# A change to a kernel

A Trainium2 kernel in raw Bass. Each change is traced through the code before it is run; then its result is given, and at the end why.

## The inputs

From the reference program:

~~~python
kernel_name = 'mk_decoder_postln_d1_seqx_r8_b52e7f'
~~~

The reference program's inputs, by name, type and shape:

~~~text
x: float32 [8, 256, 128]
ctx_1024: float32 [8, 256, 128]
L0_attn_Wq: float32 [128, 128]
L0_attn_bq: float32 [128]
L0_attn_Wk: float32 [128, 128]
L0_attn_bk: float32 [128]
L0_attn_Wv: float32 [128, 128]
L0_attn_bv: float32 [128]
L0_attn_Wo: float32 [128, 128]
L0_attn_bo: float32 [128]
L0_xattn_Wq: float32 [128, 128]
L0_xattn_bq: float32 [128]
L0_xattn_Wk: float32 [128, 128]
L0_xattn_bk: float32 [128]
L0_xattn_Wv: float32 [128, 128]
L0_xattn_bv: float32 [128]
L0_xattn_Wo: float32 [128, 128]
L0_xattn_bo: float32 [128]
L0_ffn_wqkv: float32 [2, 128, 1536]
L0_ffn_q_scale: float32 [2, 64]
L0_ffn_k_scale: float32 [2, 64]
L0_ffn_wo: float32 [2, 512, 128]
L0_ffn_ln_g: float32 [2, 128]
L0_ffn_ln_b: float32 [2, 128]
L0_ffn_w1: float32 [2, 128, 682]
L0_ffn_b1: float32 [2, 682]
L0_ffn_w2: float32 [2, 341, 128]
L0_ffn_b2: float32 [2, 128]
~~~

## The kernel

This version passes the check below. Parts that the changes do not touch are left out, as marked.

~~~python
from contextlib import ExitStack
import concourse.bass as bass
from concourse import mybir
F32 = mybir.dt.float32
F32R = mybir.dt.float32r
BF16 = mybir.dt.bfloat16
ALU = mybir.AluOpType
ACT = mybir.ActivationFunctionType
AX = mybir.AxisListType
P = 128
B = 8
T = 256
NT = T // P
H = 16
HD = 8
G = H // 4
EPS = 1e-5
STAGES = ("self", "cross", "ffn")
SM_SCALE = float(1.0 / (HD ** 0.5))
def ds(start, size):
    return bass.ds(start, size)
class Shared:
    pass
def apart(eng, sh):
    eng.sem_inc(sh.passed, 1)
class AttnMisc:
    FULL = ["xT", "oT1", "v", "mT1", "cT", "wo", "oT0", "mT0"]
    FIRST = {-1: ["xT", "v", "mT0"], 0: ["xT", "v", "mT1", "oT0", "mT0"],
             B - 1: ["oT1", "mT1", "cT", "wo", "oT0"], B: ["oT1", "cT", "wo"]}
    @classmethod
    def before(cls, step, use):
        if isinstance(step, int) and step in cls.FIRST:
            base = {-1: 0, 0: 3, B - 1: 8 * (B - 1), B: 8 * (B - 1) + 5}[step]
            return base + cls.FIRST[step].index(use)
        return step * 8 + cls.FULL.index(use)
def attention_stage(nc, sh, name, causal, dram, x_dram, ctx_dram):
    Wq, Wk, Wv, Wo, bq, bk, bv, bo = dram
    cross = ctx_dram is not None
    ctx = ExitStack()
    with ctx:
        def sb(what, shape, dt=F32):
            return ctx.enter_context(nc.sbuf_tensor(f"{name}_{what}", shape, dt))
        def sem(what):
            return sh.stack.enter_context(nc.semaphore(f"{name}_{what}"))
        w_raw = sb("w_raw", [P, 4, P])
        wT = sb("wT", [P, 4, P])
        wS = sb("wS", [P, 2, G, 4, 32])
        brow = sb("brow", [1, 2, H, HD])
        bS = sb("bS", [1, 2, G, 4, 32])
        selrow = sb("selrow", [1, 2, 4, 32])
        cols = sb("cols", [P, 2, G + 1])
        cols_s = sb("cols_s", [P, 2, G])
        bvB = sb("bvB", [P, P])
        boB = sb("boB", [P, P])
        x_in = sb("x_in", [P, 2, NT, P])
        c_in = sb("c_in", [P, 2, NT, P]) if cross else x_in
        xT = sb("xT", [P, 2, T])
        cT = sb("cT", [P, 2, T]) if cross else xT
        x_res = sb("x_res", [P, 2, NT, P])
        low = sb("low", [P, 2, T])
        qs = sb("qs", [P, 2, G, T], F32R)
# ... lines 62 to 68 stand in the diff
        rden = sb("rden", [P, 2, NT, 2, 4])
        ctxn = sb("ctxn", [P, NT, P])
        ctxT = sb("ctxT", [P, T])
        y = sb("y", [P, NT, P])
        stats = sb("stats", [P, NT, 6])
        mv = sb("mv", [P, NT, 2])
        lnv = sb("lnv", [P, NT])
        rstd = sb("rstd", [P, NT])
        bank = sh.bank
        S, TB, O, PR, MISC = bank[0:2], bank[2:4], bank[4:6], bank[6], bank[7]
        loaded = sem("loaded")
        prep_pe = sem("prep_pe")
        prep_dve = sem("prep_dve")
        prep_pool = sem("prep_pool")
        cleared = sem("cleared")
        x_loaded = [sem("x_loaded0"), sem("x_loaded1")]
        c_loaded = [sem("c_loaded0"), sem("c_loaded1")] if cross else x_loaded
# ... lines 86 to 92 left out
        s_done = sem("s_done")
        max_done = sem("max_done")
        mhi_ready = sem("mhi_ready")
        msp_ready = sem("msp_ready")
        st_done = sem("st_done")
        exp_done = sem("exp_done")
        pv_done = sem("pv_done")
        o_out = sem("o_out")
# ... lines 101 to 108 left out
        before = AttnMisc.before
        def wait(eng, s, value):
            if not isinstance(value, int) or value > 0:
                eng.wait_ge(s, value)
        def misc_begin(eng, step, use):
            wait(eng, misc_free, before(step, use))
        def misc_filled(eng, step, use):
            eng.wait_ge(misc_done, before(step, use) + 1)
        def misc_read(eng, step, use):
            eng.wait_ge(misc_free, before(step, use) + 1)
        def steps(eng, body, last_step=True):
# ... lines 120 to 126 left out
        def has_front(step):
            return not isinstance(step, int) or step < B - 1
        def has_mid(step):
            return not isinstance(step, int) or 0 <= step < B
        def has_tail(step):
            return not isinstance(step, int) or step > 0
        block = ctx.enter_context(nc.Block())
        @block.sync
        def _(eng):
# ... lines 136 to 141 left out
            def load(n, ring):
                if not (isinstance(n, int) and n < 2):
                    misc_read(eng, n - 3, "xT")
# ... lines 145 to 159 left out
        def _(eng):
            eng.memset(va[:], 0.0).then_inc(prep_pool, 1)
            eng.wait_ge(prep_pool, 1)
            eng.memset(va[:, :, :, :, HD:HD + 1], 1.0).then_inc(prep_pool, 1)
            eng.memset(msp[:], 0.0).then_inc(prep_pool, 1)
            eng.wait_ge(loaded, 128)
            def batch(n, ring):
                if cross:
                    if not (isinstance(n, int) and n < 2):
                        misc_read(eng, n - 3, "xT")
# ... lines 170 to 175 left out
                if not (isinstance(n, int) and n < 2):
                    misc_read(eng, n - 1, "wo")
# ... lines 178 to 186 left out
        def _(eng):
# ... lines 188 to 192 left out
            for n in range(2):
# ... lines 194 to 197 left out
                mm = eng.matmul(PR[:, n * 8 + G:n * 8 + G + 1],
                                selrow[0:1, n, :, :].rearrange("p j c -> p (j c)"), sh.one[0:1, 0:1],
                                start=True, stop=True)
            mm.then_inc(prep_pe, 1)
            eng.wait_ge(prep_dve, 2)
            eng.wait_ge(prep_pool, 3)
            def in_transposes(n, ring):
                misc_begin(eng, n - 1, "xT")
                if cross:
                    eng.wait_ge(x_copied, n + 1)
                half = n // 2 if isinstance(n, int) else (n - ring) // 2
                eng.wait_ge(c_loaded[ring], half * 16 + 16)
                for t in range(NT):
                    tr = eng.transpose(MISC[:, t * P:t * P + P], x_in[:, ring, t, :], sh.ident[:, :])
                if cross:
                    for t in range(NT):
                        tr = eng.transpose(MISC[:, T + t * P:T + t * P + P], c_in[:, ring, t, :], sh.ident[:, :])
                tr.then_inc(misc_done, 1)
            def project(n, ring, k):
                gp, which = k // 2, k % 2
                if k == 0:
                    misc_read(eng, n - 1, "xT")
                wait(eng, proj_out, n * 4 + k)
                src = xT if which == 0 else cT
                for gi in range(2):
                    mm = eng.matmul(PR[:, gi * T:gi * T + T],
                                    wS[:, which, 2 * gp + gi, :, :].rearrange("p j c -> p (j c)"),
# ... lines 225 to 272 stand in the diff
                use = f"mT{gp}"
                misc_begin(eng, step, use)
                eng.wait_ge(msp_ready, n * 2 + gp + 1)
                for gi in range(2):
                    for t in range(NT):
                        g = 2 * gp + gi
                        tr = eng.transpose(MISC[:, gi * T + t * P:gi * T + t * P + P],
                                           msp[:, ring, t, 4 * g:4 * g + 4, :].rearrange("p h c -> p (h c)"),
                                           sh.ident[:, :])
                tr.then_inc(misc_done, 1)
            def out_transposes(step, n, gp):
                misc_begin(eng, step, f"oT{gp}")
                eng.wait_ge(o_out, n * 2 + gp + 1)
                for t in range(NT):
                    for gi in range(2):
                        tr = eng.transpose(MISC[:, (t * 2 + gi) * P:(t * 2 + gi) * P + P],
                                           o_sb[:, gp, gi, t * P:t * P + P], sh.ident[:, :])
                tr.then_inc(misc_done, 1)
            def step(b, other):
                own = 1 - other
                for slot in range(8):
                    if has_front(b) and slot == 0:
                        in_transposes(b + 1, other)
                    if has_front(b) and slot == 7:
                        max_transposes(b, b + 1, other, 0)
                    if has_mid(b):
                        if slot == 3:
                            max_transposes(b, b, own, 1)
                        scores_T(b, own, slot)
                    if has_tail(b) and slot == 0:
                        values(b - 1, other, 7)
                    if has_mid(b) and slot > 0:
                        values(b, own, slot - 1)
                    if has_front(b) and slot in PARTS:
                        project(b + 1, other, PARTS.index(slot))
                    if has_mid(b) and slot < 2:
                        scores(b, own, slot + 6)
                    if has_front(b) and slot >= 2:
                        scores(b + 1, other, slot - 2)
                    if has_tail(b):
                        if slot == 1:
                            out_transposes(b, b - 1, 1)
                        if slot == 4:
                            misc_begin(eng, b, "cT")
                            eng.wait_ge(ctx_ready, (b - 1) * 4 + 4)
                            for t in range(NT):
                                tr = eng.transpose(MISC[:, t * P:t * P + P], ctxn[:, t, :], sh.ident[:, :])
                            tr.then_inc(misc_done, 1)
                        if slot == 5:
                            misc_begin(eng, b, "wo")
                            for t in range(NT):
                                mm = eng.matmul(MISC[:, t * P:t * P + P], ctxT[:, t * P:t * P + P],
                                                wT[:, 3, :], start=True, stop=True)
                            mm.then_inc(misc_done, 1)
                    if has_front(b) and slot == 2:
                        misc_begin(eng, b, "v")
                        for t in range(NT):
                            mm = eng.matmul(MISC[:, t * P:t * P + P], cT[:, other, t * P:t * P + P],
                                            wT[:, 2, :], start=True, stop=True)
                        mm.then_inc(misc_done, 1)
                    if has_mid(b) and slot == 6:
                        out_transposes(b, b, 0)
            steps(eng, step)
        @block.scalar
        def _(eng):
            eng.preload_act_table_set("natural_log_exp_and_others")
            eng.wait_ge(prep_dve, 3)
            def exps(n, u):
                if u < 2:
# ... lines 342 to 356 stand in the diff
                    if has_front(b) and slot == 0:
                        misc_filled(eng, b, "xT")
                        if cross:
                            eng.activation(cT[:, other, :], MISC[:, T:2 * T], ACT.Copy)
                        eng.activation(xT[:, other, :], MISC[:, 0:T], ACT.Copy).then_inc(misc_free, 1)
                    if has_mid(b):
                        exps(b, slot)
                    if has_tail(b) and slot == 0:
                        evac_out(b - 1, 1)
                    if has_mid(b) and slot == 4:
                        evac_out(b, 0)
                    if has_front(b) and slot in PARTS:
                        k = PARTS.index(slot)
                        gp, which = k // 2, k % 2
                        eng.wait_ge(proj_done, (b + 1) * 4 + k + 1)
                        for gi in range(2):
                            g = 2 * gp + gi
                            hi = eng.activation(low[:, gi, :].bitcast(F32R), PR[:, gi * T:gi * T + T],
                                                ACT.Identity, bias=cols_s[:, which, g:g + 1],
                                                scale=cols[:, which, G:G + 1])
                        hi.then_inc(low_ready, 1)
                    if has_tail(b):
                        if slot == 4:
                            misc_filled(eng, b, "cT")
                            eng.activation(ctxT[:, :], MISC[:, 0:T], ACT.Copy).then_inc(misc_free, 1)
                        if slot == 6:
                            eng.wait_ge(mv_ready, b)
                            eng.activation(lnv[:, :], mv[:, :, 1], ACT.Ln, bias=sh.eps[:, 0:1]).then_inc(ln_ready, 1)
                            eng.wait_ge(ln_ready, b)
                            eng.activation(rstd[:, :], lnv[:, :], ACT.Exp, scale=-0.5).then_inc(rstd_ready, 1)
            steps(eng, step)
        @block.vector
        def _(eng):
# ... lines 390 to 408 left out
            eng.tensor_copy(cols[:, :, :], PR[:, 0:16].rearrange("p (n c) -> p n c", n=2)[:, :, 0:G + 1])\
               .then_inc(prep_dve, 1)
            eng.wait_ge(prep_dve, 2)
            for n in range(2):
                last = eng.tensor_scalar(cols_s[:, n, :], cols[:, n, 0:G], cols[:, n, G:G + 1], None, ALU.mult)
            last.then_inc(prep_dve, 1)
            eng.wait_ge(prep_dve, 3)
            eng.wait_ge(prep_pool, 3)
            def projected(n, ring, k):
                gp, which = k // 2, k % 2
                dst = qs if which == 0 else ks
                eng.wait_ge(low_ready, n * 4 + k + 1)
                for gi in range(2):
                    g = 2 * gp + gi
                    out = eng.scalar_tensor_tensor(out=dst[:, ring, g, :], in0=PR[:, gi * T:gi * T + T],
                                                   scalar=cols[:, which, g:g + 1], in1=low[:, gi, :],
# ... lines 425 to 441 stand in the diff
                eng.wait_ge(mhi_ready, n * 2 + gp + 1)
                eng.tensor_tensor(msp[:, ring, :, hs, 1], negmax[:, ring, :, hs], msp[:, ring, :, hs, 0],
                                  ALU.subtract).then_inc(msp_ready, 1)
            def less_maxima(step, ring, gp):
                misc_filled(eng, step, f"mT{gp}")
                eng.tensor_tensor(qm[:, ring, 2 * gp:2 * gp + 2, :].rearrange("p g q -> p (g q)"), MISC[:, :],
                                  qs[:, ring, 2 * gp:2 * gp + 2, :].rearrange("p g q -> p (g q)").bitcast(F32),
                                  ALU.add).then_inc(misc_free, 1)
            def normalize(step, n, gp):
                misc_filled(eng, step, f"oT{gp}")
                o4 = MISC[:, :].rearrange("p (t g j c) -> p t (g j) c", t=NT, g=2, j=4)
                eng.reciprocal(rden[:, gp, :, :, :].rearrange("p t g j -> p t (g j)"), o4[:, :, :, HD])\
                   .then_inc(rden_ready, 1)
                eng.wait_ge(rden_ready, n * 2 + gp + 1)
                for t in range(NT):
                    out = eng.tensor_tensor(
# ... lines 458 to 463 left out
                eng.sem_inc(misc_free, 1)
            def step(b, other):
                own = 1 - other
                for slot in range(8):
                    if has_front(b) and slot == 7:
                        less_maxima(b, other, 0)
                    if has_mid(b) and slot == 3:
                        less_maxima(b, own, 1)
                    if has_front(b) and slot in PARTS:
                        projected(b + 1, other, PARTS.index(slot))
                    if has_mid(b) and slot < 2:
                        maxima(b, own, slot + 6)
                        if slot == 1:
                            spread_maxima(b, own, 1)
                    if has_front(b) and slot >= 2:
                        maxima(b + 1, other, slot - 2)
                        if slot == 5:
                            spread_maxima(b + 1, other, 0)
                    if has_tail(b):
                        if slot == 1:
                            normalize(b, b - 1, 1)
                        if slot == 5:
                            misc_filled(eng, b, "wo")
                            eng.wait_ge(res_ready, b)
                            eng.tensor_tensor(y[:, :, :], MISC[:, 0:T].rearrange("p (t c) -> p t c", t=NT),
                                              x_res[:, other, :, :], ALU.add).then_inc(misc_free, 1)
                            misc_read(eng, b, "wo")
                            for t in range(NT):
                                st = eng.bn_stats(stats[:, t, :], y[:, t, :])
                            st.then_inc(stats_ready, 1)
                            eng.wait_ge(stats_ready, b)
                            apart(eng, sh)
                            for t in range(NT):
                                ag = eng.bn_aggr(mv[:, t, :], stats[:, t, :])
                            ag.then_inc(mv_ready, 1)
                        if slot == 7:
                            eng.wait_ge(rstd_ready, b)
                            for t in range(NT):
                                out = eng.tensor_scalar(sh.x[:, ds((b - 1) * NT + t, 1), :]
                                                        .rearrange("p a c -> p (a c)"), y[:, t, :],
                                                        mv[:, t, 0:1], rstd[:, t:t + 1],
                                                        ALU.subtract, ALU.mult)
                            out.then_inc(x_ready, 1)
                    if has_front(b) and slot == 2:
                        misc_filled(eng, b, "v")
                        for t in range(NT):
                            out = eng.tensor_tensor(va[:, other, t, :, 0:HD],
                                                    MISC[:, t * P:t * P + P].rearrange("p (h c) -> p h c", c=HD),
                                                    bvB[:, :].rearrange("p (h c) -> p h c", c=HD), ALU.add)
                        out.then_inc(misc_free, 1)
                    if has_mid(b) and slot == 6:
                        normalize(b, b, 0)
            steps(eng, step)
            eng.wait_ge(x_ready, B)
L = 2
FH = 8
FD = 64
INNER = FH * FD
HID = 341
HIDS = [128, 128, HID - 256]
BAND = 192
NORM2 = 2.0 ** 20
START = 1
MIN_NORM2 = 1e-24
class FfnMisc:
    FULL = ["hT", "wo", "xT", "mean", "var"]
    PER_LAYER = 5 * B
    @classmethod
    def before(cls, layer, step, use):
        if isinstance(step, int) and (step <= 0 or step >= B - 1):
            base = {-1: 0, 0: 1, B - 1: 5 * (B - 1) - 3, B: 5 * (B - 1) + 1}[step]
            at = 0 if step <= 0 else cls.FULL.index(use) - 1
            assert at >= 0 and (use == "hT") == (step <= 0)
            return layer * cls.PER_LAYER + (base + at)
        return layer * cls.PER_LAYER + step * 5 + (cls.FULL.index(use) - 3)
def ffn_stage(nc, sh, dram):
    (wqkv_d, qscale_d, kscale_d, wo_d, lng_d, lnb_d, w1_d, b1_d, w2_d, b2_d, rot_d, band_d, band0_d) = dram
    ctx = ExitStack()
    with ctx:
        def sb(what, shape, dt=F32):
            return ctx.enter_context(nc.sbuf_tensor(f"ffn_{what}", shape, dt))
        def sem(what):
            return sh.stack.enter_context(nc.semaphore(f"ffn_{what}"))
# ... lines 547 to 554 left out
        wo = sb("wo", [P, 4, P])
# ... lines 556 to 572 left out
        negmax = sb("negmax", [P, 2, FH, NT])
# ... lines 574 to 576 left out
        probs = sb("probs", [P, 2, P + T])
# ... lines 578 to 589 left out
        PR, NV, S, PT, OT, MISC = sh.bank[0], sh.bank[1], sh.bank[2:4], sh.bank[4], sh.bank[5:7], sh.bank[7]
# ... lines 591 to 609 left out
        s_done = sem("s_done")
        max_done = sem("max_done")
        exp_done = sem("exp_done")
# ... lines 613 to 616 left out
        pv_done = sem("pv_done")
        o_out = sem("o_out")
# ... lines 619 to 630 left out
        counts = [cen2_ready, cen_ready, clip_ready, exp_done, gate_ready, hid_ready, hn_ready, inv_ready, log_ready, max_done, misc_done, misc_free, normed_ready, nv_done, nv_free, o_out, probs_ready, proj_done, pt_done, pt_out, pv_done, qk_ready, rden_ready, res_ready, rstd_ready, s_done, squared, summed, turned_ready, w1_done, w2_done, x_copied, x_ready]
# ... lines 632 to 636 left out
        before = FfnMisc.before
# ... lines 638 to 643 left out
        def misc_read(eng, l, step, use):
            eng.wait_ge(misc_free, START + before(l, step, use) + 1)
# ... lines 646 to 653 left out
        def has_front(step):
            return not isinstance(step, int) or step < B - 1
        def has_mid(step):
            return not isinstance(step, int) or 0 <= step < B
        def has_tail(step):
            return not isinstance(step, int) or step > 0
        CHUNKS = {1: [0], 2: [1], 3: [2], 4: [3], 5: [4], 6: [5], 7: [6, 7]}
        NORMS = {3: 0, 5: 1, 7: 2}
        block = ctx.enter_context(nc.Block())
        @block.sync
        def _(eng):
# ... lines 665 to 667 left out
            with eng.Fori(0, L) as l:
# ... lines 669 to 676 left out
                eng.dma_start(wo[:, :, :], wo_d[ds(l, 1), :, :].rearrange("a (c p) n -> p (a c) n", p=P))\
# ... lines 678 to 699 left out
        def _(eng):
            clears = [(probs[:, :, P:P + 64], 0.0), (ones_mean[:], 1.0 / P), (ones_head[:], 0.0),
# ... lines 702 to 708 left out
            with eng.Fori(0, L) as l:
# ... lines 710 to 728 left out
                def scale(n, ring, i):
# ... lines 730 to 734 left out
                def step(l, b, other):
                    own = 1 - other
                    if has_mid(b):
                        scale(b, own, 2)
                        scale(b, own, 3)
                    for slot in range(8):
                        if has_front(b):
                            if slot == 0:
                                copy_in(b + 1, other)
                            for c in CHUNKS.get(slot, []):
                                add(b + 1, c)
                            if slot == 4:
                                scale(b + 1, other, 0)
                            if slot == 7:
                                scale(b + 1, other, 1)
                        if has_tail(b) and slot == 5:
                            misc_read(eng, l, b, "wo")
# ... lines 752 to 760 left out
        def _(eng):
            eng.wait_ge(pool_set, 7)
            eng.wait_ge(const_set, 1)
            with eng.Fori(0, L) as l:
                eng.wait_ge(wa_in, (l + 1) * (16 * A_LOADS))
                eng.wait_ge(tables, (l + 1) * 6)
                def project(n, ring, c):
                    i, which = c // 2, c % 2
                    if c == 0:
                        misc_read(eng, l, n - 1, "hT")
# ... lines 771 to 785 left out
                def scores(n, ring, h):
# ... lines 787 to 789 left out
                    eng.wait_ge(exp_done, START + (l * B + n) * 8 + max(h - 1, 0))
                    bank = S[h % 2]
                    q, k = qk[p:p + 64, ring, i, 0, :], qk[p:p + 64, ring, i, 1, :]
                    eng.matmul(bank[:, 0:P], q[:, 0:P], k[:, 0:P], start=True, stop=False)
                    eng.matmul(bank[:, 0:P], sh.ident_b[:, :], band0[:, :], start=False, stop=True)
                    eng.matmul(bank[:, P:P + BAND], q[:, P:T], k[:, T - BAND:T], start=True, stop=False)
                    eng.matmul(bank[:, P:P + BAND], sh.ident_b[:, :], band[:, :], start=False,
                               stop=True).then_inc(s_done, 1)
                def prob_transposes(n, h):
                    eng.wait_ge(probs_ready, START + (l * B + n) * 8 + h + 1)
                    eng.wait_ge(pt_out, START + (l * B + n) * 8 + h)
                    for k in range(3):
                        tr = eng.transpose(PT[:, k * P:k * P + P], probs[:, h % 2, k * P:k * P + P], sh.ident[:, :])
                    tr.then_inc(pt_done, 1)
                def values(n, ring, h):
                    i, p = h // 2, 64 * (h % 2)
                    eng.wait_ge(pt_out, START + (l * B + n) * 8 + h + 1)
                    if h % 4 == 0:
                        eng.wait_ge(o_out, START + (l * B + n) * 2 + (h // 4 - 1 if h else 0))
                    out = OT[i // 2][p:p + 64, (i % 2) * T:(i % 2) * T + T]
                    eng.matmul(out, v[:, ring, 0, h * FD:h * FD + FD], probsT[:, h % 2, 0:T], start=True, stop=False)
                    eng.matmul(out[:, P:T], v[:, ring, 1, h * FD:h * FD + FD], probsT[:, h % 2, T:T + P],
                               start=False, stop=True).then_inc(pv_done, 1)
                def step(l, b, other):
                    own = 1 - other
                    for slot in range(8):
                        if has_mid(b):
                            scores(b, own, slot)
                            if slot == 0:
                                norms(b, 3, 5)
                        if has_front(b):
                            if slot == 0:
                                misc_begin(eng, l, b, "hT")
                                eng.wait_ge(x_copied, START + l * B + b + 2)
                                for t in range(NT):
                                    tr = eng.transpose(MISC[:, t * P:t * P + P], x_in[:, other, t, :], sh.ident[:, :])
                                tr.then_inc(misc_done, 1)
                            for c in CHUNKS.get(slot, []):
                                project(b + 1, other, c)
                            if slot == 2:
                                values_in(b + 1, other, 0, 0)
                            if slot == 3:
                                norms(b + 1, 0, 1)
                            if slot == 4:
                                values_in(b + 1, other, 1, 2)
# ... lines 835 to 838 left out
                        if has_mid(b) and slot >= 1:
                            prob_transposes(b, slot - 1)
                            if slot >= 2:
                                values(b, own, slot - 2)
                        if has_tail(b):
                            if slot == 0:
                                prob_transposes(b - 1, 7)
                                values(b - 1, other, 6)
                            if slot == 1:
                                values(b - 1, other, 7)
                            if slot == 2:
                                misc_begin(eng, l, b, "wo")
                                eng.wait_ge(o_out, START + (l * B + b) * 2)
                                for t in range(NT):
                                    for c in range(4):
                                        mm = eng.matmul(MISC[:, t * P:t * P + P], oT[:, c, t * P:t * P + P],
                                                        wo[:, c, :], start=(c == 0), stop=(c == 3))
                                mm.then_inc(misc_done, 1)
                            if slot == 3:
                                misc_begin(eng, l, b, "xT")
# ... lines 859 to 873 left out
                def up(m, place):
                    for j in range(3):
                        eng.wait_ge(hid_ready, START + (l * 4 + m) * 3)
                        for n in range(2):
                            at = n * HID + j * P
                            mm = eng.matmul(sh.bank[2 * j + n][0:HIDS[j], :], w1[:, at:at + HIDS[j]],
                                            hn[:, ds(m * (2 * T), 2 * T)], start=True, stop=True)
                        mm.then_inc(w1_done, 1)
                def down(m, place):
                    eng.wait_ge(hid_ready, START + (l * 4 + m) * 3 + 3)
                    eng.wait_ge(x_ready, START + l * 4 + m)
                    for t in range(4):
                        for j in range(3):
                            mm = eng.matmul(sh.bank[6 + place][:, t * P:t * P + P],
                                            hid[0:HIDS[j], place, j, t * P:t * P + P], w2[0:HIDS[j], j, :],
                                            start=(j == 0), stop=(j == 2))
                    mm.then_inc(w2_done, 1)
# ... lines 891 to 900 left out
        def _(eng):
            eng.wait_ge(pool_set, 7)
            with eng.Fori(0, L) as l:
# ... lines 904 to 907 left out
                def inverses(n, i):
                    eng.wait_ge(clip_ready, START + (l * B + n) * 4 + i + 1)
                    eng.wait_ge(inv_ready, START + (l * B + n) * 4 + i)
                    eng.activation(logs[:, :], clipped[:, i % 2, :], ACT.Ln, scale=NORM2).then_inc(log_ready, 1)
                    eng.wait_ge(log_ready, START + (l * B + n) * 4 + i + 1)
                    eng.wait_ge(qk_ready, START + (l * B + n) * 4 + max(i - 1, 0))
                    eng.activation(inv[:, i % 2, :], logs[:, :], ACT.Exp, scale=-0.5).then_inc(inv_ready, 1)
                def exps(n, ring, h):
                    eng.wait_ge(max_done, START + (l * B + n) * 16 + 2 * h + 2)
                    eng.wait_ge(probs_ready, START + (l * B + n) * 8 + max(h - 1, 0))
                    for t in range(NT):
                        a, w = (0, P) if t == 0 else (P, BAND)
                        ex = eng.activation(raw[:, h % 2, a:a + w], S[h % 2][:, a:a + w], ACT.Exp,
                                            bias=negmax[:, ring, h, t:t + 1],
                                            accum_out=den[:, ring, h, t:t + 1])
                    ex.then_inc(exp_done, 1)
                def evac_out(n, half):
                    eng.wait_ge(pv_done, START + (l * B + n) * 8 + 4 * half + 4)
                    eng.activation(oT[:, 2 * half:2 * half + 2, :].rearrange("p c t -> p (c t)"), OT[half][:, :],
                                   ACT.Copy).then_inc(o_out, 1)
                def step(l, b, other):
                    own = 1 - other
                    for slot in range(8):
                        if has_mid(b):
                            exps(b, own, slot)
# ... lines 933 to 936 left out
                        if has_front(b):
                            if slot == 0:
                                misc_filled(eng, l, b, "hT")
                                shifted(hT[:, other, :], misc_free)
# ... lines 941 to 944 left out
                            if slot in (2, 4):
                                t = slot // 2 - 1
                                eng.wait_ge(nv_done, START + (l * B + b + 1) * NV_USES + 2 * t + 1)
                                eng.activation(v[:, other, t, :], NV[:, :], ACT.Copy).then_inc(nv_free, 1)
                            if slot in NORMS:
                                inverses(b + 1, NORMS[slot])
                        if has_tail(b):
                            if slot == 1:
                                evac_out(b - 1, 1)
                            if slot == 3:
                                misc_filled(eng, l, b, "xT")
# ... lines 956 to 959 left out
                            if slot == 6:
# ... lines 961 to 963 left out
                                misc_read(eng, l, b, "var")
                                eng.activation(rstd[:, :], lnv[:, :], ACT.Exp, scale=-0.5).then_inc(rstd_ready, 1)
# ... lines 966 to 968 left out
                with eng.Fori(0, 4) as m:
                    for j in range(3):
                        eng.wait_ge(w1_done, START + (l * 4 + m) * 3 + j + 1)
                        eng.wait_ge(hid_ready, START + (l * 4 + m) * 3)
                        eng.activation(gate[0:HIDS[j], j, :], sh.bank[2 * j + 1][0:HIDS[j], :], ACT.Gelu,
                                       bias=b1[0:HIDS[j], 3 + j:4 + j]).then_inc(gate_ready, 1)
        @block.vector
        def _(eng):
# ... lines 977 to 980 left out
            with eng.Fori(0, L) as l:
# ... lines 982 to 998 left out
                def maxima(n, ring, h):
                    eng.wait_ge(s_done, START + (l * B + n) * 8 + h + 1)
                    for t in range(NT):
                        a, w = (0, P) if t == 0 else (P, BAND)
                        eng.tensor_reduce(negmax[:, ring, h, t:t + 1], S[h % 2][:, a:a + w], AX.X, ALU.max,
                                          negate=True).then_inc(max_done, 1)
                def normalize(n, ring, h):
                    N = l * B + n
                    eng.wait_ge(exp_done, START + N * 8 + h + 1)
# ... lines 1008 to 1010 left out
                    eng.tensor_scalar(probs[:, h % 2, 0:P], raw[:, h % 2, 0:P], rden[:, ring, h, 0:1], None,
                                      ALU.mult)
                    eng.tensor_scalar(probs[:, h % 2, P + 64:P + T], raw[:, h % 2, P:P + BAND],
# ... lines 1014 to 1017 left out
                def step(l, b, other):
                    own = 1 - other
                    for slot in range(8):
                        if has_mid(b):
                            maxima(b, own, slot)
                            if slot == 0:
                                clip(b, 3, 5)
                        if has_tail(b):
                            if slot == 0:
                                evac_T(b - 1, 7)
                            if slot == 2:
                                misc_filled(eng, l, b, "wo")
# ... lines 1030 to 1049 left out
                        if has_front(b):
# ... lines 1051 to 1055 left out
                        if has_mid(b):
                            normalize(b, own, slot)
# ... lines 1058 to 1060 left out
                with eng.Fori(0, 2) as i:
                    for place in range(2):
                        M = l * 4 + i * 2 + place
                        for j in range(3):
                            eng.wait_ge(gate_ready, START + M * 3 + j + 1)
                            eng.scalar_tensor_tensor(out=hid[0:HIDS[j], place, j, :],
                                                     in0=sh.bank[2 * j][0:HIDS[j], :],
# ... lines 1068 to 1072 left out
                        eng.tensor_tensor(xs, xs, sh.bank[6 + place][:, :], ALU.add).then_inc(x_ready, 1)
            eng.wait_ge(x_ready, START + 8)
def final_stage(nc, sh, out_d):
    ctx = ExitStack()
    with ctx:
        def sb(what, shape, dt=F32):
            return ctx.enter_context(nc.sbuf_tensor(f"last_{what}", shape, dt))
        def sem(what):
            return sh.stack.enter_context(nc.semaphore(f"last_{what}"))
# ... lines 1082 to 1090 left out
        block = ctx.enter_context(nc.Block())
# ... lines 1092 to 1108 left out
        def _(eng):
# ... lines 1110 to 1113 left out
            eng.activation(rstd[:, :], lnv[:, :], ACT.Exp, scale=-0.5).then_inc(rooted, 1)
# ... lines 1115 to 1120 left out
            eng.wait_ge(stored, 64)
def build(nc, args, out):
    x_d = args["x"].rearrange("b (t p) d -> p (b t) d", p=P)
    ctx_d = args["ctx_1024"].rearrange("b (t p) d -> p (b t) d", p=P)
    out_d = out.rearrange("b (t p) d -> p (b t) d", p=P)
    sh = Shared()
    stack = ExitStack()
    sh.stack = stack
    with stack:
        def sb(name, shape, dt=F32):
            return stack.enter_context(nc.sbuf_tensor(name, shape, dt))
        sh.x = sb("x_all", [P, B * NT, P])
        sh.x0 = sb("x0", [P, B * NT, P])
        sh.ident = sb("ident", [P, P])
        sh.ident_b = sb("ident_b", [P, P], BF16)
        sh.causal = sb("causal", [P, P], BF16)
        sh.causal_T = sb("causal_T", [P, P], BF16)
# ... lines 1138 to 1144 stand in the diff
        stored = stack.enter_context(nc.semaphore("stored"))
        with nc.Block() as block:
            @block.sync
            def _(eng):
                eng.dma_start(sh.ident[:, :], args["c_ident"]).then_inc(const_loaded, 16)
                eng.dma_start(cm[:, 0, :], args["c_causal"]).then_inc(const_loaded, 16)
                eng.dma_start(cm[:, 1, :], args["c_causal_T"]).then_inc(const_loaded, 16)
            @block.vector
            def _(eng):
                eng.memset(sh.one[:, :], 1.0)
                eng.memset(sh.eps[:, :], EPS)
                eng.wait_ge(const_loaded, 48)
                eng.tensor_copy(sh.ident_b[:, :], sh.ident[:, :])
                eng.tensor_copy(sh.causal[:, :], cm[:, 0, :])
                eng.tensor_copy(sh.causal_T[:, :], cm[:, 1, :]).then_inc(const_ready, 1)
        for name, causal, cd in (("self", True, None), ("cross", False, ctx_d)):
            if name not in STAGES:
                continue
            p = "L0_attn_" if name == "self" else "L0_xattn_"
            attention_stage(nc, sh, name, causal, [args[p + k] for k in ("Wq", "Wk", "Wv", "Wo", "bq", "bk", "bv", "bo")],
                            x_d, cd)
        if "ffn" in STAGES:
            kept = stack.enter_context(nc.semaphore("kept"))
# ... lines 1168 to 1179 left out
            ffn_stage(nc, sh, [args[f + k] for k in ("wqkv", "q_scale", "k_scale", "wo", "ln_g", "ln_b", "w1", "b1",
# ... lines 1181 to 1188 left out
NEG = -1e30
def host_constants(np):
    i = np.arange(P)
    causal = np.where(i[None, :] <= i[:, None], 0, NEG).astype(np.float32)
# ... lines 1193 to 1202 left out
    scale = np.power(base[None, :], power[:, None]).astype(np.float32)
    scale = np.concatenate([scale, scale], axis=-1)
# ... lines 1205 to 1208 left out
    rot[0, 0] = (cos * scale).T * (8 * root)
    rot[0, 1] = (sign * sin * scale).T * (8 * root)
    rot[1, 0] = (cos / scale).T * root
    rot[1, 1] = (sign * sin / scale).T * root
    rot = np.concatenate([rot, rot], axis=2).transpose(2, 0, 1, 3).reshape(P, 4 * T)
    return {"c_ident": np.eye(P, dtype=np.float32), "c_causal": causal, "c_causal_T": np.ascontiguousarray(causal.T),
# ... lines 1215 to 1229 left out
~~~

## The check

Each version is built for the chip and then run in the instruction-level simulator with its race detector on. The run must end, and the outputs must be finite and agree with the reference within bounds. A version can fail by a data race, a semaphore race, a deadlock, NaN or inf, wrong values, a read of memory that it has not written, or a refusal by the build. The simulator fills memory that was never written with NaN and refuses most reads of bytes that still belong to an earlier tile.

## Change 1, to the kernel above

~~~diff
--- before.py
+++ after.py
@@ -62,7 +62,7 @@
         ks = sb("ks", [P, 2, G, T], F32R)
         qm = sb("qm", [P, 2, G, T], F32R)
         va = sb("va", [P, 2, NT, H, 32])
-        probs = sb("probs", [P, 2, NT, 2, T])
+        probs = sb("probs", [P, 2, 2, 2, T])
         negmax = sb("negmax", [P, 2, NT, H])
         msp = sb("msp", [P, 2, NT, H, 32])
         o_sb = sb("o_sb", [P, 2, 2, T])
@@ -225,48 +225,50 @@
                                     src[:, ring, :], start=True, stop=True)
                 mm.then_inc(proj_done, 1)
             def scores(n, ring, u):
-                gp, j = u // 4, u % 4
-                if j == 0:
+                gp, jp, t = u // 4, u % 4 // 2, u % 2
+                if u % 4 == 0:
                     eng.wait_ge(proj_out, n * 4 + 2 * gp + 2)
-                for t in range(NT):
-                    wait(eng, max_done, n * 16 + 2 * u + t - 1)
-                    for gi in range(2):
-                        g = 2 * gp + gi
-                        mm = eng.matmul(S[t][:, gi * T:gi * T + T], qs[32 * j:32 * j + 32, ring, g, t * P:t * P + P],
-                                        ks[32 * j:32 * j + 32, ring, g, :], start=True, stop=not causal)
-                        if causal:
-                            mm = eng.matmul(S[t][:, gi * T + t * P:gi * T + t * P + P], sh.ident_b[:, :],
+                wait(eng, max_done, n * 8 + u)
+                for gi in range(2):
+                    for jj in range(2):
+                        p = 32 * (2 * jp + jj)
+                        mm = eng.matmul(S[jj][:, gi * T:gi * T + T],
+                                        qs[p:p + 32, ring, 2 * gp + gi, t * P:t * P + P],
+                                        ks[p:p + 32, ring, 2 * gp + gi, :], start=True, stop=not causal)
+                    if causal:
+                        for bank in S:
+                            mm = eng.matmul(bank[:, gi * T + t * P:gi * T + t * P + P], sh.ident_b[:, :],
                                             sh.causal[:, :], start=False, stop=True)
-                    mm.then_inc(s_done, 1)
+                mm.then_inc(s_done, 1)
             def scores_T(n, ring, u):
-                gp, j = u // 4, u % 4
-                if j == 0:
-                    misc_read(eng, n if gp else n - 1, "mT1" if gp else "mT0")
-                for t in range(NT):
-                    wait(eng, exp_done, n * 16 + 2 * u + t - 1)
-                    q0 = t * P if causal else 0
-                    for gi in range(2):
-                        g = 2 * gp + gi
-                        mm = eng.matmul(TB[t][:, gi * T:gi * T + T],
-                                        ks[32 * j:32 * j + 32, ring, g, t * P:t * P + P],
-                                        qm[32 * j:32 * j + 32, ring, g, :], start=True, stop=not causal)
-                        if causal:
-                            mm = eng.matmul(TB[t][:, gi * T + q0:gi * T + q0 + P], sh.ident_b[:, :],
+                gp, jp, t = u // 4, u % 4 // 2, u % 2
+                if u % 4 == 0:
+                    misc_read(eng, n if u else n - 1, "mT1" if u else "mT0")
+                wait(eng, exp_done, n * 8 + u)
+                for gi in range(2):
+                    for jj in range(2):
+                        p = 32 * (2 * jp + jj)
+                        mm = eng.matmul(TB[jj][:, gi * T:gi * T + T],
+                                        ks[p:p + 32, ring, 2 * gp + gi, t * P:t * P + P],
+                                        qm[p:p + 32, ring, 2 * gp + gi, :], start=True, stop=not causal)
+                    if causal:
+                        for bank in TB:
+                            mm = eng.matmul(bank[:, gi * T + t * P:gi * T + t * P + P], sh.ident_b[:, :],
                                             sh.causal_T[:, :], start=False, stop=True)
-                    mm.then_inc(st_done, 1)
+                mm.then_inc(st_done, 1)
             def values(n, ring, u):
-                gp, j = u // 4, u % 4
-                eng.wait_ge(exp_done, n * 16 + 2 * u + 2)
+                gp, jp, t = u // 4, u % 4 // 2, u % 2
+                eng.wait_ge(exp_done, n * 8 + u + 1)
                 if u == 0:
                     misc_read(eng, n - 1, "v")
-                if j == 0:
+                if u % 4 == 0:
                     wait(eng, o_out, n * 2 + gp - 1)
+                q0 = t * P if causal else 0
                 for gi in range(2):
-                    h = 4 * (2 * gp + gi) + j
-                    for t in range(NT):
-                        q0 = t * P if causal else 0
-                        mm = eng.matmul(O[gp][32 * j:32 * j + 32, gi * T + q0:gi * T + T],
-                                        va[:, ring, t, h, :], probs[:, u % 2, t, gi, q0:T],
+                    for jj in range(2):
+                        j = 2 * jp + jj
+                        mm = eng.matmul(O[gi][32 * j:32 * j + 32, gp * T + q0:gp * T + T],
+                                        va[:, ring, t, 4 * (2 * gp + gi) + j, :], probs[:, u % 2, jj, gi, q0:T],
                                         start=(t == 0), stop=(t == NT - 1))
                 mm.then_inc(pv_done, 1)
             def max_transposes(step, n, ring, gp):
@@ -342,15 +344,15 @@
                     wait(eng, pv_done, n * 8 + u - 1)
                 else:
                     eng.wait_ge(pv_done, n * 8 + u - 1)
-                for t in range(NT):
-                    eng.wait_ge(st_done, n * 16 + 2 * u + t + 1)
-                    q0 = t * P if causal else 0
-                    eng.activation(probs[:, u % 2, t, :, q0:T],
-                                   TB[t][:, :].rearrange("p (g q) -> p g q", g=2)[:, :, q0:T],
-                                   ACT.Exp, scale=SM_SCALE).then_inc(exp_done, 1)
+                eng.wait_ge(st_done, n * 8 + u + 1)
+                q0 = (u % 2) * P if causal else 0
+                eng.activation(probs[:, u % 2, :, :, q0:T],
+                               sh.banks[1][:, :].rearrange("p (b a q) -> p b a q", b=2, a=2)[:, :, :, q0:T],
+                               ACT.Exp, scale=SM_SCALE).then_inc(exp_done, 1)
             def evac_out(n, gp):
                 eng.wait_ge(pv_done, n * 8 + 4 * gp + 4)
-                eng.activation(o_sb[:, gp, :, :].rearrange("p g q -> p (g q)"), O[gp][:, :],
+                eng.activation(o_sb[:, gp, :, :],
+                               sh.banks[2][:, :].rearrange("p (g h q) -> p g h q", g=2, h=2)[:, :, gp, :],
                                ACT.Copy).then_inc(o_out, 1)
             def step(b, other):
                 for slot in range(8):
@@ -425,17 +427,16 @@
                                                    op0=ALU.add, op1=ALU.subtract)
                 out.then_inc(proj_out, 1)
             def maxima(n, ring, u):
-                gp, j = u // 4, u % 4
-                for t in range(NT):
-                    nk = (t + 1) * P if causal else T
-                    eng.wait_ge(s_done, n * 16 + 2 * u + t + 1)
-                    h = 8 * gp + j
-                    eng.tensor_reduce(negmax[:, ring, t, h:h + 5:4],
-                                      S[t][:, :].rearrange("p (g k) -> p g k", g=2)[:, :, 0:nk],
-                                      AX.X, ALU.max, negate=True).then_inc(max_done, 1)
+                gp, jp, t = u // 4, u % 4 // 2, u % 2
+                nk = (t + 1) * P if causal else T
+                eng.wait_ge(s_done, n * 8 + u + 1)
+                eng.tensor_reduce(negmax[:, ring, t, 8 * gp:8 * gp + 8]
+                                  .rearrange("p (a c b) -> p c b a", c=2, b=2)[:, jp, :, :],
+                                  sh.banks[0][:, :].rearrange("p (b a k) -> p b a k", b=2, a=2)[:, :, :, 0:nk],
+                                  AX.X, ALU.max, negate=True).then_inc(max_done, 1)
             def spread_maxima(n, ring, gp):
                 hs = slice(8 * gp, 8 * gp + 8)
-                eng.wait_ge(max_done, n * 16 + 8 * gp + 8)
+                eng.wait_ge(max_done, n * 8 + 4 * gp + 4)
                 eng.tensor_copy(msp[:, ring, :, hs, 0:1].bitcast(F32R),
                                 negmax[:, ring, :, hs].rearrange("p t (h a) -> p t h a", a=1))\
                    .then_inc(mhi_ready, 1)
@@ -1138,7 +1139,8 @@
         sh.one = sb("one", [1, 1])
         sh.eps = sb("eps", [P, 1])
         cm = sb("causal_raw", [P, 2, P])
-        sh.bank = [stack.enter_context(nc.psum_tensor(f"bank{i}", [P, 512], F32)) for i in range(8)]
+        sh.banks = [stack.enter_context(nc.psum_tensor(f"banks{i}", [P, 2 * 512], F32)) for i in range(4)]
+        sh.bank = [sh.banks[i // 2][:, (i % 2) * 512:(i % 2) * 512 + 512] for i in range(8)]
         const_loaded = stack.enter_context(nc.semaphore("const_loaded"))
         const_ready = stack.enter_context(nc.semaphore("const_ready"))
         sh.passed = stack.enter_context(nc.semaphore("passed"))
~~~

### Trace

1. Hunks in order.
 - `probs` is re-spelled `[P, 2, 2, 2, T]`; NT is 2, so the bytes are unchanged.
 - `scores`: a unit becomes (gp, head pair jp, query tile t). It writes S[jj] and increments `s_done` once per unit instead of twice.
 - `scores_T`: the same change on TB[jj] and `st_done`.
 - `values`: one key tile t per unit. The output moves from `O[gp][..., gi*T...]` to `O[gi][..., gp*T...]`.
 - `exps`: one activation over both TB banks, with one `exp_done` per unit.
 - `evac_out`: reads half gp of both O banks.
 - `maxima`: one reduce over both S banks, with one `max_done` per unit. `spread_maxima` gets a new count.
 - `build`: four two-bank PSUM tensors, with `sh.bank` as slices of them.

2. Are the slices the right banks? Each `banks{i}` row is 1024 fp32 = 4096 bytes, two banks, and four of them make 16 KiB, all of PSUM. `sh.bank[i]` starts at (i%2)*2048 bytes of its tensor. So S is banks[0], TB is banks[1], O is banks[2], and PR and MISC are the halves of banks[3]. The FFN's `S = sh.bank[2:4]` still takes two list entries. In `scores`, `for bank in S` binds a name local to that function. Every matmul output stays within 512 columns of one slice. The Trainium skill's advanced page allows one instruction to read several PSUM banks, so the wide reduce, Exp and Copy are legal in that respect.

3. Do score accumulations survive the bit clearing? Causal unit u=1 has t=1: for gi=0, start into S[0][0:256], start into S[1][0:256], then masks on columns 128:256 of both. For gi=1, starts into columns 256:512, then masks on 384:512. The second start clears the bits of the bank, but the gi=0 mask has already been added. Data are not cleared. Row tiles: S[0] receives row p for both gi, and S[1] receives p+32. The two row tiles therefore write different banks, and the full-height masks come later in the TensorE queue. `scores_T` has the same structure.

4. Score counts. `scores(n,·,u)` waits for `max_done >= n*8+u`. For n=0, u=0 this is 0 and is skipped. For n=0, u=1 it is 1, met by maxima(0). For n=3, u=6 it is 30, met by 24 plus six reduces. For n=7, u=7 it is 63. Maxima waits for `s_done >= n*8+u+1`, the matching single increment. `spread_maxima` gp=0 waits for n*8+4, which covers u=0..3: pairs 0 and 1 at both t. gp=1 waits for n*8+8. The increment sits on the last matmul, and matmuls complete in order, so the reduce sees both banks complete.

5. Exp and PV counts. `scores_T` u waits for `exp_done >= n*8+u`, so TB has been read for u-1. `exps` waits for `st_done >= n*8+u+1` and `pv_done >= n*8+u-1`, which means values(u-2), the previous user of probs[u%2], is done. `values` u waits for n*8+u+1. Is there a cycle? In slot 5 PE issues scores_T(5), which needs exps(4); that needs values(2), issued at slot 3. At slot 0, scores_T(b,0) needs exps(b-1,7), which needs values(b-1,5), issued at slot 6. Every producer precedes its consumer, so no cycle is present.

6. Layouts. The negmax view `(a c b)` maps to h = 8gp+4a+2c+b, with a=gi, c=jp, b=jj. That equals 4*(2gp+gi)+j with j=2jp+jj. After `[:, jp]` its order is (b, a), the same as the input `(b a k)`. The Exp output dims are (jj, gi, q) and its input is (bank=jj, a=gi, q); `values` reads `probs[:, u%2, jj, gi, q0:T]`, which matches. For causal t=1, q0=128 both when written and when read, so no unwritten column is touched. `evac_out` gives (gi, q) into `o_sb[:, gp]`, which `out_transposes` reads as `o_sb[:, gp, gi, ...]`.

7. Does the split PV group survive? u=0 (t=0) opens quadrants 0 and 1 of O[0] and O[1] on columns 0:256. u=1 adds into the same quadrants, to columns 128:256 when causal. No other start hits those bank-quadrants between the two. u=4 opens gp=1 there and clears the bits of columns 0:256, but those groups were finished by u=3. The sums are right.

8. Is an O bank read by ScalarE while TensorE writes it? Formerly gp=0 lived entirely in O[0] and gp=1 in O[1]. Now both gps use both banks. `values` at u=4 waits `wait(eng, o_out, n * 2 + gp - 1)`, which for n=3, gp=1 is 6. That is evac_out(2,0) and evac_out(2,1) and earlier; evac_out(3,0) would make it 7. Its other wait is `exp_done >= 3*8+5 = 29`, raised by exps(3,4).
 ScalarE in slot 4 issues `exps(b, 4)` and only then `evac_out(b, 0)`. That evacuation waits for `pv_done >= 28`, i.e. values(3). So exps(3,4) releases values(3,4), while evac_out(3,0) may still be reading columns 0:256 of both O banks. values(3,4) writes columns 256:512 of O[0] and O[1], quadrants 0 and 1. The bytes are disjoint, but bank and quadrant are the same.

9. Could another wait order them? Between values(3) and values(4) PE has, in slot 4: perhaps a `project` (which waits on an earlier `proj_out`), scores(b+1,2) (which waits for two reduces of the next batch), and the cT transposes (which wait for mT1's release and `ctx_ready`). In slot 5, scores_T(5) waits for `exp_done` 29 again. None waits on a ScalarE instruction issued after exps(4). The first PE wait on `o_out` for this evacuation is `out_transposes(b, b, 0)` at slot 6, `o_out >= 2b+1`, too late. The PARTS values are left out, but a slot-4 ScalarE projection copy follows the evacuation, and a slot-5 `project` follows values(4), so they cannot close it.

10. The other half has the same gap. values(b,0) in slot 1 waits for `o_out >= 2b-1`, which is evac_out(b-1,0). evac_out(b-1,1), issued on ScalarE after exps(b,0), reads both O banks and may still run. At n=0 the u=4 case already exists: `wait` with 0 is skipped entirely, so values(0,4) against evac_out(0,0) is the first occurrence.

11. How much does it matter? The Trainium skill's PSUM page says that a TensorE write and a ScalarE read of one bank and quadrant at once raise a collision even at disjoint columns, and that synchronization must go by bank, not by address. Scores_T(5) stands before values(4) on PE, so in simulated time the evacuation may finish first; no semaphore guarantees it. A detector going by order reports it in either case. One that compares only bytes, or only actual overlap, might not.

12. Weighing: shapes, counts, masks and accumulation bits agree, and no cycle exists. The remaining fault is the unordered same-bank access on O between `evac_out(0,0)` and `values(0,4)`, first met in the self-attention stage. The forecast is a race by PSUM bank conflict, with some chance that it escapes through timing or byte-wise checking.

Verdict before the run: it fails with a data race (chance of passing: 27 in 100).

### Result

The version failed with a data race.

~~~text
PsumBankConflict: PSUM bank conflict (core 0): PE WRITE(banks2) and the earlier Activation READ(banks2) both use PSUM bank 4, partitions 0-31, and nothing orders them: the earlier instruction is Activation instruction #22 and engine PE is only synchronized with Activation instructions through #21.
Prior Instruction I-1354 : ACT Activation wait:S[self_pv_done]>=4 out=[dt.float32@self_o_sb_set:[[1024, 128], [1, 512]]] in=[dt.float32@banks2_set:[[1024, 128], [512, 2], [1, 256]], 0, 1, 0] func=ActivationFunctionType.Copy  update:S[self_o_out]++1
Current Instruction I-452 :  PE Matmult wait:S[self_exp_done]>=5 out=[dt.float32@banks2_set+256:[[1024, 32], [1, 256]]] in=[dt.float32@self_probs_set:[[2048, 128], [1, 256]], dt.float32@self_va_set+256:[[2048, 128], [1, 32]]] start_tensor_calc=True stop_tensor_calc=False tile_size=(128, 32) tile_position=(0, 0) 
~~~

## Trying a fix

Steps 8 and 10 found this fault: PE I-452, `self_exp_done` >= 5, is `values` at u=4; Activation I-1354, `self_pv_done` >= 4, is `evac_out(0, 0)`. A repair must make both groups wait through the preceding evacuation, so `o_out` needs `n * 2 + gp`.

~~~diff
--- before.py
+++ after.py
@@ -263,5 +263,5 @@
                     misc_read(eng, n - 1, "v")
                 if u % 4 == 0:
-                    wait(eng, o_out, n * 2 + gp - 1)
+                    wait(eng, o_out, n * 2 + gp)
                 q0 = t * P if causal else 0
                 for gi in range(2):
~~~

The new wait is 2n for u=0 and 2n+1 for u=4, so every earlier evacuation of both O banks is counted. Each evacuation needs `values` 3 or 7, which PE issues one slot earlier, so no cycle arises. The first wait, at zero, is still skipped rightly. A second fault behind this one is the main risk, as the cross stage has not yet been reached; the traced counts make it small. Chance of passing: 88 in 100.

The patched version passed the check.

The run confirms that the one-line patch passes; the patched version was not run on a chip. It cures the fault by ordering each new group behind the last evacuation of both O banks. It gives up the overlap of that evacuation with the next group's first PV matmuls. The line also closes the u=0 gap, which no run tested alone. The second fault that the forecast weighed did not appear.

## Why change 1 failed

The deciding rule is order by bank and 32-partition quadrant, not by address; it stands in the Trainium skill's PSUM page. Before the change each gp had its own bank, `O[gp]`, so a guard of `n * 2 + gp - 1` named evac_out(n-1, gp), the last reader of the bank written. By that page a chip is harmed whenever the two accesses overlap in time: a collision error and, mostly, wrong data read.

The trace in hindsight. Step 8 decided it, and step 9 checked that no other printed PE wait before values(4) covers the evacuation. Step 9 met the left-out PARTS and argued around it by issue order; the message agrees. Step 11's doubt, whether a check "that compares only bytes" would miss it, is settled: the checker goes by bank and partitions. Step 10's second gap, values(b,0) against evac_out(b-1,1), was not reported by the failing run. In the patched version it is closed by the same line: the guard is 2b there, and evac_out(b-1,1) is the increment that brings `o_out` to 2b.

To carry over. When a change re-divides PSUM banks between a writer and its evacuation, recount each existing wait by bank and 32-partition quadrant. Disjoint columns do not excuse a guard that names an earlier evacuation.
